# A change to a kernel

A Trainium2 kernel in raw Bass. Each change is traced through the code before it is run; then its result is given, and at the end why.

## The inputs

From the reference program:

~~~python
kernel_name = 'mk_gnn_preln_d4_gnn_r32_7fdc14'
~~~

The reference program's inputs, by name, type and shape:

~~~text
x: float32 [3125, 128]
src: int32 [53125]
dst: int32 [53125]
edge_type_8: int32 [53125]
edge_weight: float32 [53125]
L0_gnn_W1: float32 [128, 128]
L0_gnn_W2: float32 [128, 128]
L0_gnn_a_s: float32 [128]
L0_gnn_a_t: float32 [128]
L1_gnn_weight: float32 [4, 128, 128]
L1_gnn_w_comp: float32 [8, 4]
L1_gnn_root_weight: float32 [128, 128]
L1_gnn_bias: float32 [128]
L2_gnn_W1: float32 [128, 128]
L2_gnn_b1: float32 [128]
L2_gnn_g1: float32 [128]
L2_gnn_be1: float32 [128]
L2_gnn_W2: float32 [128, 128]
L2_gnn_b2: float32 [128]
L2_gnn_g2: float32 [128]
L2_gnn_be2: float32 [128]
L3_gnn_Wq1: float32 [128, 128]
L3_gnn_bq1: float32 [128]
L3_gnn_Wk1: float32 [128, 128]
L3_gnn_bk1: float32 [128]
L3_gnn_Wv1: float32 [128, 128]
L3_gnn_bv1: float32 [128]
L3_gnn_We1: float32 [1, 128]
L3_gnn_Ws1: float32 [128, 128]
L3_gnn_bs1: float32 [128]
L3_gnn_Wq2: float32 [128, 128]
L3_gnn_bq2: float32 [128]
L3_gnn_Wk2: float32 [128, 128]
L3_gnn_bk2: float32 [128]
L3_gnn_Wv2: float32 [128, 128]
L3_gnn_bv2: float32 [128]
L3_gnn_We2: float32 [1, 128]
L3_gnn_Ws2: float32 [128, 128]
L3_gnn_bs2: float32 [128]
~~~

## The kernel

This version passes the check below. Parts that the changes do not touch are left out, as marked.

~~~python
import concourse.bass as bass
from concourse import mybir
from contextlib import ExitStack
class Tally:
    def __init__(self, sem):
        self.sem, self.n, self.at = sem, 0, None
    def enter(self, i, per):
        self.at = (i, per, self.n)
    def leave(self, trips):
        _, per, start = self.at
        self.n, self.at = start + per * trips, None
    def leave_iteration(self):
        assert self.n - self.at[2] == self.at[1], (self.n - self.at[2], self.at[1])
    def step(self, instruction):
        instruction.then_inc(self.sem, 1)
        self.n += 1
        return self.value()
    def value(self):
        return self.n if self.at is None else self.at[0] * self.at[1] + self.n
def gnn_stack_kernel(nc, A, out):
    f32, bf16, i32, u32 = mybir.dt.float32, mybir.dt.bfloat16, mybir.dt.int32, mybir.dt.uint32
    ALU, ACT, AX = mybir.AluOpType, mybir.ActivationFunctionType, mybir.AxisListType
    ds = bass.ds
    N, D = A["x"].shape
    E = A["src"].shape[0]
    P = 128
    TPG, GPC = 4, 8
    TPC = TPG * GPC
    NCH = -(-E // (P * TPC))
    T = NCH * TPC
    EP = T * P
    NB = 2 * -(-(N + P) // (2 * P))
    NP = NB * P
    NPAIR = NB // 2
    NG = NCH * GPC
    SPAN = TPG * P
    R1, R2, R3 = (P * t + 1 for t in range(1, TPG))
    assert TPG == 4 and R1 * R2 * R3 < 1 << 24
    QS = 2
    FREE = GPC
    LRING = 9
    AHEAD = 4
    ONE = 8
    HEADS, HD = 4, D // 4
    NREL, NBASE = A["L1_gnn_w_comp"].shape
    BIG = 1e30
    EPS = 1e-5
    LASTROWS = N - (N // P) * P
    FULLB = N // P
    assert NP % NCH == 0 and NCH * TPC * P - E < P and TPC * HEADS == P
    ctx = ExitStack()
    with ctx:
        ctx.enter_context(nc.allow_non_contiguous_dma(reason="columns of a few vectors, and one value for each window"))
        def sb(name, shape, dt=f32):
            return ctx.enter_context(nc.sbuf_tensor(name, shape, dt))
        def sem(name):
            return ctx.enter_context(nc.semaphore(name))
        def dram(name, shape, dt=f32):
            return nc.dram_tensor(name, shape, dt).ap()
# ... lines 60 to 76 left out
        iota_j = sb("iota_window", [P, P])
        zeros_w = sb("zero_weights", [P, P], bf16)
        neg_iota_p = sb("minus_partition", [P, 1])
        ones_row = sb("ones_row", [1, P])
# ... lines 81 to 95 left out
        nbI = sb("shared_node", [1, NCH], i32)
        Sb = sb("edge_node_onehot", [P, GPC, TPG, P])
        prod = sb("query_key_products", [P, 2, TPG * D])
        msg = sb("messages", [P, 2, TPG, D])
        STa = sb("window_distance", [P, 2, TPG * P], bf16)
        ST = sb("node_edge_onehot", [P, 2, TPG * P])
# ... lines 102 to 113 left out
        SF = sb("tile_forward_max", [1, HEADS, TPC + 1])
# ... lines 115 to 152 left out
        ring4 = ring[:].rearrange("p (t w) -> p t w", w=2 * D)
        stage = Sb[:].rearrange("p g t j -> p (g t j)")
        stage2 = [stage[:, 0:1024], stage[:, 1024:2048]]
        hdT = vbuf[:, 0:NP]
        lrows = ring[:, 0:LRING * TPG * D].rearrange("p (t w) -> p t w", w=D)
        dinvT = ring[:, LRING * TPG * D:LRING * TPG * D + NP]
        W1nat, W2nat, g1nat, g2nat = (prod[:, 0, m * D:(m + 1) * D] for m in range(4))
        node_work = STa[:].rearrange("p k n -> p (k n)").bitcast(f32)
        stats, mv, exN2 = (node_work[:, NB * a:NB * (a + n)].rearrange("p (b n) -> p b n", n=n)
                           for a, n in ((0, 6), (6, 2), (8, 8)))
        extblk = msg[0:8, 0, 0:2, :]
        tmpA = msg[:, 1, 0:2, :]
        blk2 = prod[:, 0, 0:2 * P].rearrange("p (k n) -> p k n", n=P)
        basisW = prod[:, 1, :].rearrange("p (b d) -> p b d", d=D)
# ... lines 167 to 176 left out
        dst_rel = numT[0:TPC, NCH * P:2 * NCH * P].rearrange("q (c p) -> q c p", p=P)
        drow_out = msg[0:TPC].rearrange("p a t d -> p (a t d)").bitcast(bf16)[:, 0:NCH * P].rearrange("q (c p) -> q c p", p=P)
        wx = hT[:].rearrange("p (b d) -> p b d", d=D)
        QX = [ctx.enter_context(nc.psum_tensor(f"QX{i}", [P, TPG, 256], f32)) for i in range(2)]
        NU = [ctx.enter_context(nc.psum_tensor(f"NU{i}", [P, 512], f32)) for i in range(2)]
        MID = ctx.enter_context(nc.psum_tensor("MID", [P, 512], f32))
        MTB = ctx.enter_context(nc.psum_tensor("MTB", [P, 512], f32))
        EX = [MID, MTB]
        QXf = [q[:].rearrange("p t w -> p (t w)") for q in QX]
        names = """spans_ready consts_ready edges_zeroed edges_loaded dst_copied pads_stored dst_loaded x_zeroed x_loaded
            weights_in1  lanes_ready lanesT_ready  drow_stored pen_stored pen_loaded idx_ready
            wT_ready wT_used wmul_ready prep_done src_ready
            dve act_own pool_own
            k_used v_kept rows_used
            drow_in0 drow_in1 st_ready expand_done prod_done qwe_kept
            alpha_ready xT_ready scans_ready rows_ready rowscan_ready cols_ready M_ready MT_ready am_ready
            delta_ready fac_psum ident_ready wprep_done we_ready r0_ready tab_kept rescaled gsum_done lin_used p_ready fac_ready msg_ready s_ready nu_ready nu_used factors_ready
            zeroed stats_ready sqrt_done norm_ready h_row hT_psum hT_block tab_psum staged stored0 stored1
            gcn_pre_psum gcn_pre_used
# ... lines 196 to 198 left out
        S = {n: sem(n) for n in names}
        gathered = [sem(f"gathered{g}") for g in range(GPC)]
        lgathered = [sem(f"linear_gathered{g}") for g in range(LRING)]
        qwin_in = [sem(f"qwin_in{g}") for g in range(GPC)]
        NDL = 16 * (3 * HEADS + 3)
        STORES = [2, 1, 1, 1, 2, 2]
        NWEIGHTS = 6 + 2 * 10 + 4 + 6
        PER = {False: 8, True: 14}
        SBASE = [0, 4 * NG, 5 * NG, NG, 2 * NG, 3 * NG]
        STB = [16 + 16 * NPAIR * sum(STORES[:n + 1]) for n in range(6)]
        block = ctx.enter_context(nc.Block())
        ATT = [dict(k=0, H=1, table=att0_d, width=132, win=q0_d, ww=4, v0=0),
               dict(k=1, H=HEADS, table=kv_d, width=2 * D, win=q_d, ww=132, v0=D),
               dict(k=2, H=HEADS, table=kv_d, width=2 * D, win=q_d, ww=132, v0=D)]
        LIN = [dict(k=0, table=rel_d, idx=relI), dict(k=1, table=gcn_d, idx=srcI), dict(k=2, table=gcn_d, idx=srcI)]
        ORDER = ["att0", "lin0", "lin1", "lin2", "att1", "att2"]
# ... lines 215 to 217 left out
        def _(sp):
# ... lines 219 to 254 left out
            def store_tables(n, parts):
                with sp.Fori(0, NPAIR) as i:
                    for k in range(2):
                        sp.wait_ge(S["staged"], ONE + 2 * NPAIR * n + 2 * i + k + 1)
                        for m, (table, width, off) in enumerate(parts):
                            ins = sp.dma_start(table[ds((2 * i + k) * P, P), :], stage2[k][:, off:off + width])
                            ins.then_inc(S[f"stored{k}"], 16)
            def attention_inputs(a):
# ... lines 263 to 291 left out
        def _(pool):
# ... lines 293 to 303 left out
            pool.memset(pe8[:], 1.0)
            pool.memset(zeros_w[:], 0.0)
            for q in range(2):
                pool.memset(WeH8[q][:], 0.0)
# ... lines 308 to 328 left out
            def linear_gathers(n, p):
                pool.wait_ge(S["stored0"], STB[n])
                pool.wait_ge(S["stored1"], STB[n])
                for k in range(NG):
                    K = NG * p["k"] + k
                    if k >= LRING:
                        pool.wait_ge(S["rows_used"], K - LRING + 1)
                    for t in range(TPG):
                        pool.indirect_dma_start(
                            out=lrows[:, TPG * (K % LRING) + t, :], out_offset=None, in_=p["table"],
                            in_offset=bass.IndirectOffsetOnAxis(ap=p["idx"][:, TPG * k + t:TPG * k + t + 1].bitcast(u32), axis=0)
                        ).then_inc(lgathered[K % LRING], 16)
            pool.wait_ge(S["idx_ready"], 2)
            attention_gathers(0, ATT[0], ("v_kept",), (0,))
# ... lines 343 to 347 left out
        def _(act):
# ... lines 349 to 354 left out
            def load(dst, src):
                act.dma_start(dst, src).then_inc(S["weights_in1"], 16)
# ... lines 357 to 376 left out
            SC = HD ** -0.5
# ... lines 378 to 391 left out
            def deviations(m):
                act.wait_ge(S["stats_ready"], m + 1)
                act.activation(rstd[:], mv[:, :, 1], ACT.Sqrt, bias=eps_t[:]).then_inc(S["sqrt_done"], 1)
            def normed_blocks(i, k, m):
                act.wait_ge(S["hT_psum"], ONE + NB * m + 2 * i + k - 1)
                act.activation(hrow[:, k, :], xN[:, ds(2 * i + k, 1), :].rearrange("p a d -> p (a d)"), ACT.Relu,
                               bias=nbias[:, ds(2 * i + k, 1)], scale=rstd[:, ds(2 * i + k, 1)]).then_inc(S["h_row"], 1)
            def stage_table(i, k, n):
                act.wait_ge(S["tab_psum"], ONE + NB * n + 2 * i + k + 1)
                act.wait_ge(S[f"stored{k}"], (STB[n - 1] if n else 16) + i * (16 * STORES[n]))
                if n == 0:
                    act.copy(stage2[k][:, 0:132], QXf[k][:, 0:132]).then_inc(S["tab_kept"], 1)
                elif n == 1:
                    act.copy(stage2[k][:, 0:NREL * D], QXf[k][:, 0:NREL * D]).then_inc(S["staged"], 1)
                elif n in (2, 3):
                    act.activation(stage2[k][:, 0:D], QXf[k][:, 0:D], ACT.Copy,
                                   scale=dinvN[:, ds(2 * i + k, 1)]).then_inc(S["staged"], 1)
                else:
                    act.copy(stage2[k][:, 0:388], QXf[k][:, 0:388]).then_inc(S["staged"], 1)
            def norm_tables(m, n):
                deviations(m)
                act.wait_ge(S["norm_ready"], m + 1)
                for k in range(2):
                    normed_blocks(0, k, m)
                with act.Fori(0, NPAIR - 1) as i:
                    for k in range(2):
                        normed_blocks(i + 1, k, m)
                        stage_table(i, k, n)
                for k in range(2):
                    stage_table(NPAIR - 1, k, n)
            def attention(a):
# ... lines 423 to 429 left out
                def targets(c, g):
                    if g % (GPC // 2) == 0:
                        act.wait_ge(S[f"drow_in{g // (GPC // 2)}"], 16 * cb + 16 * (c + 1))
                    q = g % (GPC // 2) * TPG * P
                    act.wait_ge(S["expand_done"], ONE + b + GPC * c + g - 1)
                    own.step(act.activation(STa[:, g % 2, :], drow_sb[:, g // (GPC // 2), q:q + TPG * P], ACT.Square,
                                            bias=neg_iota_p[:]))
                    act.wait_ge(own.sem, own.value())
                    act.activation(ST[:, g % 2, :], STa[:, g % 2, :], ACT.Relu, bias=1.0, scale=-1.0
                                   ).then_inc(S["st_ready"], 1)
                def values(c, g):
                    act.wait_ge(gathered[g], gb + 16 * TPG * (c + 1))
                    if not isinstance(c, int):
                        act.wait_ge(S["msg_ready"], ONE + b + GPC * (c - 1) + g + 1)
                    act.copy(vals[:, TPG * g:TPG * g + TPG, :], rows[:, TPG * g:TPG * g + TPG, v0:v0 + vw]
                             ).then_inc(S["v_kept"], 1)
                def edge_terms(c, g):
                    act.wait_ge(S["k_used"], (a["k"] - 1) * (NG + FREE) + FREE + GPC * c + g + 1)
                    act.wait_ge(S["alpha_ready"], ONE + cb + c)
                    act.copy(qwe[:, :, TPG * g:TPG * (g + 1)].rearrange("p h t -> p t h"),
                             QX[g % 2][:, :, D:D + HEADS]).then_inc(S["qwe_kept"], 1)
                def front(c):
                    for g in range(GPC):
                        if g + 2 < GPC:
                            targets(c, g + 2)
                        values(c, g)
                        if L3 and g:
                            edge_terms(c, g - 1)
                    if L3:
                        edge_terms(c, GPC - 1)
                def exponentials(c):
                    act.wait_ge(S["am_ready"], ONE + cb + c + 1)
                    act.wait_ge(S["nu_ready"], ONE + b + GPC * c)
                    rws = H if L3 else 2
                    act.activation(pe8[:, 0:rws, :], am[:, 0:rws, :], ACT.Exp).then_inc(S["p_ready"], 1)
                    act.wait_ge(S["fac_psum"], cb + c + 1)
                    act.wait_ge(S["rescaled"], ONE + cb + c)
                    act.activation(facs[:, 0:1], MTB[:, P:P + 1], ACT.Exp)
                    ex = 8 if L3 else 3
                    act.activation(facs[0:ex, 1:2], MTB[0:ex, P + 1:P + 2], ACT.Exp).then_inc(S["fac_ready"], 1)
                for g in range(2):
                    targets(0, g)
# ... lines 472 to 481 left out
            def copy_blocks(i, k, f, src):
                b = ds((2 * i + k) * P, P)
                act.wait_ge(S["fin_psum"], ONE + NB * f + 2 * i + k - 1)
                if f in (1, 3, 4):
                    act.copy(blkT[:, k, :], hT[:, b])
                if f in (3, 4):
                    act.copy(extblk[:, k, :], extT[:, b])
                act.copy(numblk[:, k, :], src[:, b]).then_inc(S["blk_copied"], 1)
# ... lines 490 to 507 left out
            def graph_norm(j):
                act.wait_ge(S["numT_ready"], 3 + j)
                act.activation(vbuf[:, 0:N], numT[:, 0:N], ACT.Identity, accum_out=small[:, 0:1]).then_inc(S["gsum_ready"], 1)
                act.wait_ge(S["gsq_ready"], 2 * j + 1)
                act.activation(vbuf[:, 0:N], numT[:, 0:N], ACT.Square, bias=small[:, 2:3], accum_out=small[:, 3:4]
                               ).then_inc(S["gsum_ready"], 1)
                act.wait_ge(S["gsum_psum"], 2 * j + 2)
                act.activation(small[:, 4:5], MTB[:, 1:2], ACT.Sqrt, bias=eps_t[:], scale=1.0 / (N * D)).then_inc(S["sqrt_done"], 1)
                act.wait_ge(S["gsq_ready"], 2 * j + 2)
                act.activation(hT[:], numT[:], ACT.Relu, bias=small[:, 7:8], scale=small[:, 6:7]).then_inc(S["hT_all"], 1)
# ... lines 518 to 544 left out
        def _(dve):
# ... lines 546 to 548 left out
            def then(ins):
                dve.wait_ge(d.sem, d.step(ins))
            def tt(o, x, y, op):
                return dve.tensor_tensor(o, x, y, op)
# ... lines 553 to 592 left out
            then(dve.tensor_copy(srcI[:, 0:T], MID[:, 0:T]))
            dve.scalar_tensor_tensor(relI[:, 0:T], srcI[:, 0:T], float(NREL), MTB[:, 0:T], ALU.mult, ALU.add)
            dve.tensor_copy(ewP[:], QXf[0][:, 0:T])
            dve.tensor_copy(dstP[:], NU[0][:, 0:T])
            dve.tensor_copy(startP[:], NU[1][:, 0:T]).then_inc(S["idx_ready"], 2)
            dve.memset(numS[:], 0.0).then_inc(S["zeroed"], 1)
            for q in range(NBASE):
# ... lines 600 to 612 left out
            def norm_stats(m):
                for b in range(NB):
                    last = dve.bn_stats(stats[:, b, :], xN[:, b, :])
                then(last)
                for b in range(NB):
                    last = dve.bn_aggr(mv[:, b, :], stats[:, b, :])
                last.then_inc(S["stats_ready"], 1)
                dve.wait_ge(S["sqrt_done"], m + 1 + (2 if m == 3 else 0))
                then(dve.reciprocal(rstd[:], rstd[:]))
                dve.scalar_tensor_tensor(nbias[:], mv[:, :, 0], -1.0, rstd[:], ALU.mult, ALU.mult).then_inc(S["norm_ready"], 1)
            def transposed_block(i, k, m, n, to):
                dve.wait_ge(S["hT_psum"], ONE + NB * m + 2 * i + k + 1)
                if n:
                    dve.tensor_copy(hT[:, ds((2 * i + k) * P, P)], NU[k][:, 256:384])
                dve.wait_ge(S["tab_psum"], ONE + NB * n + 2 * i + k - 1)
                dve.tensor_copy(to[:, k, :], NU[k][:, 256:384]).then_inc(S["hT_block"], 1)
            def norm_tables(m, n):
                norm_stats(m)
                with dve.Fori(0, NPAIR) as i:
                    for k in range(2):
                        transposed_block(i, k, m, n, blkT)
                    if n == 0:
                        for k in range(2):
                            dve.wait_ge(S["tab_kept"], 2 * i + k + 1)
                            dve.tensor_copy(wx[:, ds(2 * i + k, 1), :].rearrange("p a d -> p (a d)"), QXf[k][:, 0:D])
                            tt(stage2[k][:, 132:133], stage2[k][:, 130:131], stage2[k][:, 131:132], ALU.max
                               ).then_inc(S["staged"], 1)
            def span_base(c, g):
                return dve.value_load(span_baseI[0:1, ds(c * GPC + g, 1)], min_val=0, max_val=N)
            def attention(a):
                b, cb, H = att_base(a), a["k"] * NCH, a["H"]
                L3 = a["k"] > 0
                LN = P
# ... lines 646 to 657 left out
                def products(c, g):
                    dve.wait_ge(S["expand_done"], ONE + b + GPC * c + g + 1)
                    dve.wait_ge(gathered[g], gb + 16 * TPG * (c + 1))
                    if g >= 2:
                        dve.wait_ge(d.sem, d.value())
                    tt(prod[:, g % 2, :].rearrange("p (t w) -> p t w", w=D), QX[g % 2][:, :, 0:D],
                       rows[:, TPG * g:TPG * g + TPG, 0:D], ALU.mult).then_inc(S["k_used"], 1)
                def head_sums(c, g):
                    dve.wait_ge(S["k_used"], kb + GPC * c + g + 1)
                    d.step(dve.tensor_reduce(
                        alphax[:, :, TPG * g:TPG * g + TPG].rearrange("p h t -> p t h"),
                        prod[:, g % 2, :].rearrange("p (t h d) -> p t h d", t=TPG, h=HEADS), AX.X, ALU.add))
                def at(x, c):
                    return x[:, c, :] if isinstance(c, int) else x[:, ds(c, 1), :].rearrange("p a d -> p (a d)")
                def softmax_factors(c, shared, ahead):
                    def onehots(g0, g1):
                        for g in range(g0, g1):
                            tt(Sb[:, g], iota_j[:].unsqueeze(1).broadcast_to([P, TPG, P]),
                               dstP[:, ds(c * TPC + TPG * g, TPG)].unsqueeze(2).broadcast_to([P, TPG, P]),
                               ALU.is_equal).then_inc(S["s_ready"], 1)
# ... lines 678 to 718 left out
                    dve.wait_ge(S["MT_ready"], cb + c + 1)
                    mt = MTB[:, 0:LN].rearrange("p (h t) -> p h t", h=HEADS)
                    last = tt(am[:, 0:H, :], alpha[:, 0:H, :], mt[:, 0:H, :], ALU.subtract)
                    if not L3:
# ... lines 723 to 725 left out
                    dl = delta[:, :, 0:H]
                    mnew = MTB[0:1, 0:LN].rearrange("p (h t) -> p h t", h=HEADS)[:, 0:H, 0].unsqueeze(1).broadcast_to([1, 2, H])
                    then(tt(dl, rin[:, 0:H, 0].unsqueeze(1).broadcast_to([1, 2, H]), mnew, ALU.subtract))
                    dve.tensor_scalar(delta_feat[:].rearrange("p (h d) -> p h d", h=H),
# ... lines 730 to 748 left out
                def add_sums(c, g, base):
                    dve.wait_ge(S["nu_ready"], ONE + b + GPC * c + g + 1)
                    dve.wait_ge(S["nu_used"], ONE + b + GPC * c + g)
                    w = ds(base, SPAN)
                    tt(numS[:, w], numS[:, w], NU[g % 2][:], ALU.add)
                    tt(extS[0:ex, w], extS[0:ex, w], EX[g % 2][0:ex, 0:SPAN], ALU.add).then_inc(S["nu_used"], 1)
                def messages(c, g):
                    dve.wait_ge(S["v_kept"], vb + GPC * c + g + 1)
                    dve.wait_ge(S["nu_ready"], ONE + b + GPC * c + max(g - 1, 0))
                    v = vals[:, TPG * g:TPG * g + TPG, 0:D].rearrange("p t (h d) -> p t h d", h=H)
                    f = pe8[:, 0:H, TPG * g:TPG * g + TPG].rearrange("p h t -> p t h").unsqueeze(3).broadcast_to([P, TPG, H, D // H])
                    tt(msg[:, g % 2].rearrange("p t (h d) -> p t h d", h=H), v, f, ALU.mult).then_inc(S["msg_ready"], 1)
                def chunk(c, ahead):
                    shared = dve.value_load(nbI[0:1, ds(c, 1)], min_val=0, max_val=N)
# ... lines 763 to 786 left out
                d.leave(NCH - 1)
                chunk(NCH - 1, False)
                dve.wait_ge(S["nu_used"], ONE + b + NG)
            def linear(p):
                for k in range(2):
                    dve.wait_ge(S[f"stored{k}"], STB[1 + p["k"]])
                def onehots(k):
                    K = NG * p["k"] + k
                    if k >= GPC:
                        dve.wait_ge(S["rows_used"], K - GPC + 1)
                    tt(Sb[:, k % GPC], iota_j[:].unsqueeze(1).broadcast_to([P, TPG, P]),
                       dstP[:, TPG * k:TPG * k + TPG].unsqueeze(2).broadcast_to([P, TPG, P]),
                       ALU.is_equal).then_inc(S["s_ready"], 1)
                for k in range(AHEAD):
                    onehots(k)
                for k in range(NG):
                    K = NG * p["k"] + k
# ... lines 804 to 810 left out
                    base = span_base(k // GPC, k % GPC)
                    dve.wait_ge(S["rows_used"], K + 1)
                    if k:
                        dve.wait_ge(S["lin_used"], K)
                    w = ds(base, SPAN)
                    tt(numS[:, w], numS[:, w], NU[k % 2][:], ALU.add).then_inc(S["lin_used"], 1)
                dve.wait_ge(S["lin_used"], NG * (p["k"] + 1))
            def extras():
                dve.wait_ge(S["ext_psum"], EXT[0] + 1)
                EXT[0] += 1
                then(dve.tensor_copy(exN[:].rearrange("p b e -> p (b e)"), MID[:, 0:8 * NB]))
            EXT = [0]
# ... lines 823 to 832 left out
            with dve.Fori(0, NPAIR) as i:
                d.enter(i, 2)
                for k in range(2):
                    b = ds(2 * i + k, 1)
                    dve.wait_ge(S["fin_psum"], ONE + 2 * i + k + 1)
                    dve.scalar_tensor_tensor(tmpA[:, k, :], wx[:, b, :].rearrange("p a d -> p (a d)"), exN2[:, b, 1], NU[k][:, 0:P],
                                             ALU.mult, ALU.add).then_inc(S["fin_used"], 1)
                    dve.wait_ge(S["fin_used"], ONE + 2 * i + k + 1)
                    xb = xN[:, b, :].rearrange("p a d -> p (a d)")
                    d.step(dve.scalar_tensor_tensor(xb, tmpA[:, k, :], exN2[:, b, 3], xb, ALU.mult, ALU.add))
                d.leave_iteration()
            d.leave(NPAIR)
            dve.wait_ge(d.sem, d.value())
            dve.wait_ge(S["deg_sqrt"], 1)
            then(dve.reciprocal(dinvN[:], dinvN[:]))
            dve.memset(numS[:], 0.0)
            dve.memset(done_mark[:], 0.0).then_inc(S["zeroed"], 1)
            norm_tables(1, 1)
            linear(LIN[0])
            dve.memset(done_mark[:], 0.0).then_inc(S["numT_ready"], 1)
            with dve.Fori(0, NPAIR) as i:
                for k in range(2):
                    xb = xN[:, ds(2 * i + k, 1), :].rearrange("p a d -> p (a d)")
                    dve.wait_ge(S["fin_psum"], ONE + NB + 2 * i + k + 1)
                    dve.scalar_tensor_tensor(xb, NU[k][:, 0:P], 0.0, xb, ALU.max, ALU.add).then_inc(S["fin_used"], 1)
            dve.wait_ge(S["fin_used"], ONE + 2 * NB)
            then(dve.memset(numS[:], 0.0))
            norm_tables(2, 2)
            def graph_layer(j):
                for q in range(13):
                    dve.wait_ge(S["gcn_pre_psum"], 13 * j + q + 1)
                    w = slice(256 * q, 256 * q + 256)
                    tt(hdT[:, w], QXf[q % 2][:, 0:256], dinvT[:, w], ALU.mult).then_inc(S["gcn_pre_used"], 1)
                linear(LIN[1 + j])
                then(tt(numT[:], numT[:], hdT, ALU.add))
                tt(numT[:], numT[:], dinvT, ALU.mult).then_inc(S["numT_ready"], 1)
                dve.wait_ge(S["gsum_ready"], 2 * j + 1)
                bc, gc, bec = (gcol[:, 3 * j + m:3 * j + m + 1] for m in range(3))
                dve.scalar_tensor_tensor(small[:, 1:2], bc, float(N), small[:, 0:1], ALU.mult, ALU.add
                                         ).then_inc(S["gsum_done"], 1)
                dve.wait_ge(S["gsum_psum"], 2 * j + 1)
                dve.scalar_tensor_tensor(small[:, 2:3], MTB[:, 0:1], -1.0 / (N * D), bc, ALU.mult, ALU.add).then_inc(S["gsq_ready"], 1)
                dve.wait_ge(S["sqrt_done"], 3 + j + 1)
                then(dve.reciprocal(small[:, 5:6], small[:, 4:5]))
                then(tt(small[:, 6:7], small[:, 5:6], gc, ALU.mult))
                dve.scalar_tensor_tensor(small[:, 7:8], small[:, 2:3], small[:, 6:7], bec, ALU.mult, ALU.add
                                         ).then_inc(S["gsq_ready"], 1)
                dve.wait_ge(S["hT_all"], j + 1)
                then(dve.memset(numS[:], 0.0))
            graph_layer(0)
            graph_layer(1)
            with dve.Fori(0, NPAIR) as i:
                for k in range(2):
                    xb = xN[:, ds(2 * i + k, 1), :].rearrange("p a d -> p (a d)")
                    dve.wait_ge(S["fin_psum"], ONE + 2 * NB + 2 * i + k + 1)
                    tt(xb, NU[k][:, 0:P], xb, ALU.add).then_inc(S["fin_used"], 1)
            dve.wait_ge(S["fin_used"], ONE + 3 * NB)
            then(dve.memset(extS[:], 0.0))
            norm_tables(3, 4)
            for j in range(2):
                attention(ATT[1 + j])
                dve.memset(done_mark[:], 0.0).then_inc(S["numT_ready"], 1)
                extras()
                then(dve.tensor_scalar(exN2[:, :, 0:4], exN[:, :, 0:4], 1e-30, None, ALU.max))
                then(dve.reciprocal(exN2[:, :, 4:8], exN2[:, :, 0:4]))
                with dve.Fori(0, NPAIR) as i:
                    d.enter(i, 2 + 2 * j)
                    for k in range(2):
                        b = ds(2 * i + k, 1)
                        dve.wait_ge(S["fin_psum"], ONE + (3 + j) * NB + 2 * i + k + 1)
                        rden = exN2[:, b, 4:8].rearrange("p a h -> p (a h)").unsqueeze(2).broadcast_to([P, HEADS, HD])
                        then(tt(tmpA[:, k, :].rearrange("p (h d) -> p h d", h=HEADS),
                                NU[k][:, 0:P].rearrange("p (h d) -> p h d", h=HEADS), rden, ALU.mult))
                        if j == 0:
                            dve.wait_ge(S["hT_psum"], ONE + 4 * NB + 2 * i + k - 1)
                            tt(hrow[:, k, :], tmpA[:, k, :], NU[k][:, P:2 * P], ALU.add).then_inc(S["h_row"], 1)
                        else:
                            then(tt(tmpA[:, k, :], tmpA[:, k, :], NU[k][:, P:2 * P], ALU.add))
                            xb = xN[:, b, :].rearrange("p a d -> p (a d)")
                            tt(xb, tmpA[:, k, :], xb, ALU.add).then_inc(S["xo_ready"], 1)
                    d.leave_iteration()
                    for k in range(2 if j == 0 else 0):
                        transposed_block(i, k, 4, 5, blk2)
                d.leave(NPAIR)
                if j == 0:
                    dve.wait_ge(S["fin_psum"], ONE + 4 * NB)
                    dve.memset(numS[:], 0.0)
                    then(dve.memset(extS[:], 0.0))
        @block.tensor
        def _(pe):
            I = ident
            for name in ("expand_done", "nu_ready", "hT_psum", "tab_psum", "fin_psum"):
                pe.sem_inc(S[name], ONE)
            def mm(o, l, r, start=True, stop=True):
                return pe.matmul(o, l, r, start=start, stop=stop)
            pe.wait_ge(S["ident_ready"], 1)
            pe.wait_ge(S["src_ready"], 2)
            for x, to in ((src_in, MID[:]), (type_in, MTB[:]), (ew_in, QXf[0])):
                for c in range(NCH):
                    last = pe.transpose(to[:, TPC * c:TPC * (c + 1)], x[:, c, :], I[0:TPC, 0:TPC])
                last.then_inc(S["lanesT_ready"], 1)
            pe.wait_ge(S["weights_in1"], 16 * NWEIGHTS)
            pe.transpose(QXf[1][:, 0:D], W1nat, I[:])
            pe.transpose(QXf[1][:, D:2 * D], g1nat, I[:])
            pe.transpose(QXf[1][:, 2 * D:3 * D], g2nat, I[:])
            mm(QXf[1][:, 3 * D:3 * D + 1], W1nat, acol[:, 0:1])
            mm(QXf[1][:, 3 * D + 1:3 * D + 2], W2nat, acol[:, 1:2])
            for q in range(2):
                last = pe.transpose(QXf[1][:, 512 + D * q:512 + D * (q + 1)], Rq[q][:, 2 * D:3 * D], I[:])
            last.then_inc(S["wT_ready"], 1)
            pe.wait_ge(S["lanes_ready"], 1)
            for x, to in ((dst_rel, NU[0][:]), (dst3[0][0:TPC], NU[1][:])):
                for c in range(NCH):
                    last = pe.transpose(to[:, TPC * c:TPC * (c + 1)], x[:, c, :], I[0:TPC, 0:TPC])
                last.then_inc(S["lanesT_ready"], 1)
            pe.wait_ge(S["wT_used"], 1)
            pe.wait_ge(S["we_ready"], 2)
            for q in range(2):
                mm(QXf[0][:, 512 + 4 * q:516 + 4 * q], wqT[:, q, :], WeH8[q][:, 4:8])
                mm(QXf[0][0:1, 520 + 4 * q:524 + 4 * q], wecol[:, 2 + q:3 + q], WeH8[q][:, 4:8])
                last = pe.transpose(QXf[0][0:8, 640 + 128 * q:768 + 128 * q], WeH8[q][:], I[:])
            last.then_inc(S["wmul_ready"], 1)
            pe.wait_ge(S["wprep_done"], 1)
            pe.wait_ge(S["idx_ready"], 2)
            pe.wait_ge(S["r0_ready"], 2)
            def transpose_row(i, k, m, n):
                pe.wait_ge(S["h_row"], ONE + NB * m + 2 * i + k + 1)
                pe.wait_ge(S["hT_block"], ONE + NB * n + 2 * i + k - 1)
                pe.transpose(NU[k][:, 256:384], hrow[:, k, :], I[:]).then_inc(S["hT_psum"], 1)
            def table_block(i, k, n, block):
                pe.wait_ge(S["hT_block"], ONE + NB * n + 2 * i + k + 1)
                pe.wait_ge(S["staged"], ONE + NB * n + 2 * i + k - 1)
                h = block[:, k, :]
                if n == 0:
                    last = mm(QXf[k][:, 0:132], h, R0[:])
                elif n == 1:
                    w = Wr[:].rearrange("p r d -> p (r d)")
                    mm(QXf[k][:, 0:512], h, w[:, 0:512])
                    last = mm(QXf[k][:, 512:1024], h, w[:, 512:1024])
                elif n in (2, 3):
                    last = mm(QXf[k][:, 0:D], h, (G1T, G2T)[n - 2][:])
                else:
                    mm(QXf[k][:, 0:388], h, Rq[n - 4][:], stop=False)
                    last = mm(QXf[k][:, 0:388], ones_row[:], bq[n - 4][:], start=False)
                last.then_inc(S["tab_psum"], 1)
            def norm_tables(m, n):
                for k in range(2):
                    transpose_row(0, k, m, n)
                with pe.Fori(0, NPAIR - 1) as i:
                    for k in range(2):
                        table_block(i, k, n, blkT)
                        transpose_row(i + 1, k, m, n)
                for k in range(2):
                    table_block(NPAIR - 1, k, n, blkT)
            pe.wait_ge(S["spans_ready"], 1)
            def offsets(c, g):
                v = pe.value_load(tile_offI[0:1, ds(c * GPC + g, 1)], min_val=0, max_val=R1 * R2 * R3 - 1)
                v2 = v // R1
                return [0, v % R1, v2 % R2, v2 // R2]
            def clear(bank, rows):
                mm(bank[0:rows, 0:SPAN], zeros_w[:, 0:rows],
                   fpen[:, 0:TPG, :].rearrange("q c p -> q (c p)"), True, False)
            def attention(a):
                b, cb, H = att_base(a), a["k"] * NCH, a["H"]
                L3 = a["k"] > 0
                LN = P
                ex = 8 if L3 else 3
                kb = (a["k"] - 1) * (NG + FREE) + FREE
                sb0 = SBASE[a["k"]]
                def expand(c, g):
                    pe.wait_ge(S["st_ready"], ONE + b + GPC * c + g + 1)
                    pe.wait_ge(qwin_in[g], 16 * TPG * cb + 16 * TPG * (c + 1))
                    if L3:
                        pe.wait_ge(S["k_used"], kb + GPC * c + max(g - 1, 0))
                        pe.wait_ge(S["qwe_kept"], ONE + (a["k"] - 1) * NG + GPC * c + max(g - 1, 0))
                    elif g == 0:
                        pe.wait_ge(S["am_ready"], ONE + cb + c)
                    for t in range(TPG):
                        to = QX[g % 2][:, t, 0:132] if L3 else QXf[0][:, 4 * (TPG * g + t):4 * (TPG * g + t) + 4]
                        last = mm(to, ST[:, g % 2, t * P:(t + 1) * P], qwin[:, g % QS, t, 0:a["ww"]])
                    last.then_inc(S["expand_done"], 1)
                def softmax_moves(c, ahead):
                    pe.wait_ge(S["alpha_ready"], ONE + cb + c + 1)
                    x = (alpha if L3 else alphax)[:].rearrange("p h t -> p (h t)")
                    pe.transpose(MID[:, 0:P], x, I[:]).then_inc(S["xT_ready"], 1)
                    pe.wait_ge(S["scans_ready"], cb + c + 1)
                    mm(MID[0:1, P:2 * P], Fs[:, P - 1:P], I[:])
                    mm(MID[0:1, 2 * P:3 * P], Bs[:, 0:1], I[:]).then_inc(S["rows_ready"], 1)
                    pe.wait_ge(S["rowscan_ready"], cb + c + 1)
                    mm(MID[:, 384:385], before_row[:], ones_row[:, 0:1])
                    mm(MID[:, 385:386], after_row[:], ones_row[:, 0:1]).then_inc(S["cols_ready"], 1)
                    pe.wait_ge(S["M_ready"], cb + c + 1)
                    pe.transpose(MTB[:, 0:P], Ms[:], I[:]).then_inc(S["MT_ready"], 1)
                    if ahead and L3:
                        expand(c + 1, 0)
                    pe.wait_ge(S["delta_ready"], cb + c + 1)
                    mm(MTB[:, P:P + 1], delta_feat[:], ones_row[:, 0:1])
                    mm(MTB[0:ex, P + 1:P + 2], (delta_ext3 if L3 else delta_ext0)[:, 0:ex], ones_row[:, 0:1]
                       ).then_inc(S["fac_psum"], 1)
                    pe.wait_ge(S["factors_ready"], cb + c + 1)
                def window_sums(c, g):
                    off = offsets(c, g)
                    pe.wait_ge(S["s_ready"], sb0 + GPC * c + g + 1)
                    pe.wait_ge(S["nu_used"], ONE + b + GPC * c + max(g - 1, 0))
                    clear(EX[g % 2], 8)
                    for t in range(TPG):
                        mm(EX[g % 2][0:ex, ds(off[t], P)], pe8[:, 0:ex, TPG * g + t], Sb[:, g, t, :], False, t == TPG - 1)
                    clear(NU[g % 2], P)
                    pe.wait_ge(S["msg_ready"], ONE + b + GPC * c + g + 1)
                    for t in range(TPG):
                        last = mm(NU[g % 2][:, ds(off[t], P)], msg[:, g % 2, t, :], Sb[:, g, t, :], False, t == TPG - 1)
                    last.then_inc(S["nu_ready"], 1)
                for g in range(GPC):
                    expand(0, g)
                with pe.Fori(0, NCH - 1) as c:
                    softmax_moves(c, True)
                    if not L3:
                        expand(c + 1, 0)
                    for g in range(GPC):
                        if g + 1 < GPC:
                            expand(c + 1, g + 1)
                        window_sums(c, g)
                softmax_moves(NCH - 1, False)
                for g in range(GPC):
                    window_sums(NCH - 1, g)
            def linear(p):
                for k in range(NG):
                    K = NG * p["k"] + k
                    off = offsets(k // GPC, k % GPC)
                    if K >= 2:
                        pe.wait_ge(S["lin_used"], K - 1)
                    clear(NU[k % 2], P)
                    pe.wait_ge(S["s_ready"], SBASE[3 + p["k"]] + k + 1)
                    pe.wait_ge(lgathered[K % LRING], 16 * TPG * (K // LRING + 1))
                    for t in range(TPG):
                        last = mm(NU[k % 2][:, ds(off[t], P)], lrows[:, TPG * (K % LRING) + t, :], Sb[:, k % GPC, t, :],
                                  False, t == TPG - 1)
                    last.then_inc(S["rows_used"], 1)
            def transposes_of_extras(j):
                pe.wait_ge(S["numT_ready"], (1, 5, 6)[j])
                for b in range(NB):
                    last = pe.transpose(MID[:, 8 * b:8 * b + 8], extT[:, b * P:(b + 1) * P], I[0:8, 0:8])
                last.then_inc(S["ext_psum"], 1)
            def finish_block(i, k, f):
                pe.wait_ge(S["blk_copied"], NB * f + 2 * i + k + 1)
                pe.wait_ge(S["fin_used"] if f < 3 else (S["h_row"] if f == 3 else S["xo_ready"]),
                           ONE + (NB * f if f < 3 else (4 * NB if f == 3 else 0)) + 2 * i + k - 1)
                if f == 3:
                    pe.wait_ge(S["hT_block"], ONE + 5 * NB + 2 * i + k - 1)
                o = NU[k][:, 0:P]
                if f in (0, 2):
                    last = pe.transpose(o, numblk[:, k, :], I[:])
                elif f == 1:
                    mm(o, numblk[:, k, :], I[:], stop=False)
                    mm(o, blkT[:, k, :], rootW[:], start=False, stop=False)
                    last = mm(o, ones_row[:], brow[:, 0, :], start=False)
                else:
                    mm(o, numblk[:, k, :], I[:], stop=False)
                    mm(o, extblk[:, k, :], WeH8T[f - 3][:], start=False)
                    o2 = NU[k][:, P:2 * P]
                    mm(o2, blkT[:, k, :], Wsk[f - 3][:], stop=False)
                    last = mm(o2, ones_row[:], brow[:, 1 + f - 3, :], start=False)
                last.then_inc(S["fin_psum"], 1)
            def self_loops(j):
                for q in range(13):
                    if q > 1:
                        pe.wait_ge(S["gcn_pre_used"], 13 * j + q - 1)
                    if q == 0:
                        pe.wait_ge(S["staged"], ONE + NB * (3 + j))
                    mm(QXf[q % 2][:, 0:256], (G1T, G2T)[j][:], hT[:, 256 * q:256 * q + 256]).then_inc(S["gcn_pre_psum"], 1)
            def graph_sums(j):
                pe.wait_ge(S["gsum_done"], j + 1)
                mm(MTB[:, 0:1], ones_f[:], small[:, 1:2]).then_inc(S["gsum_psum"], 1)
                pe.wait_ge(S["gsum_ready"], 2 * j + 2)
                mm(MTB[:, 1:2], ones_f[:], small[:, 3:4]).then_inc(S["gsum_psum"], 1)
            norm_tables(0, 0)
            attention(ATT[0])
            transposes_of_extras(0)
            with pe.Fori(0, NPAIR) as i:
                for k in range(2):
                    finish_block(i, k, 0)
            norm_tables(1, 1)
            pe.wait_ge(S["staged"], ONE + NB * 2)
            for q in range(13):
                pe.wait_ge(S["deg_sqrt"], max(q, 1))
                mm(QXf[q % 2][:, 0:256], sel_deg[:], extT[:, 256 * q:256 * q + 256]).then_inc(S["deg_psum"], 1)
            linear(LIN[0])
            with pe.Fori(0, NPAIR) as i:
                for k in range(2):
                    finish_block(i, k, 1)
            norm_tables(2, 2)
            self_loops(0)
            linear(LIN[1])
            graph_sums(0)
            with pe.Fori(0, NPAIR) as i:
                for k in range(2):
                    table_block(i, k, 3, blkT)
            self_loops(1)
            linear(LIN[2])
            graph_sums(1)
            with pe.Fori(0, NPAIR) as i:
                for k in range(2):
                    finish_block(i, k, 2)
            norm_tables(3, 4)
            attention(ATT[1])
            transposes_of_extras(1)
            with pe.Fori(0, NPAIR) as i:
                for k in range(2):
                    finish_block(i, k, 3)
                for k in range(2):
                    transpose_row(i, k, 4, 5)
                for k in range(2):
                    table_block(i, k, 5, blk2)
            attention(ATT[2])
            transposes_of_extras(2)
            with pe.Fori(0, NPAIR) as i:
                for k in range(2):
                    finish_block(i, k, 4)
def kernel(**inputs):
    import numpy as _np
    import concourse.bacc as _bacc
    from concourse import mybir as _mybir
    from concourse.bass_utils import run_bass_kernel_spmd as _run
    nc = _bacc.Bacc("TRN2", target_bir_lowering=False, num_devices=1)
    arrays, args = {}, {}
    for name, value in inputs.items():
        a = _np.ascontiguousarray(value)
        arrays[f"in_{name}_dram"] = a
        args[name] = nc.dram_tensor(f"in_{name}_dram", a.shape, _mybir.dt.from_np(a.dtype), kind="ExternalInput").ap()
    out = nc.dram_tensor("out_0_dram", inputs["x"].shape, _mybir.dt.float32, kind="ExternalOutput").ap()
    gnn_stack_kernel(nc, args, out)
    r = _run(nc, [arrays], core_ids=[0])
    return r.results[0]["out_0_dram"]
~~~

## The check

Each version is built for the chip and then run in the instruction-level simulator with its race detector on. The run must end, and the outputs must be finite and agree with the reference within bounds. A version can fail by a data race, a semaphore race, a deadlock, NaN or inf, wrong values, a read of memory that it has not written, or a refusal by the build. The simulator fills memory that was never written with NaN and refuses most reads of bytes that still belong to an earlier tile.

## Change 1, to the kernel above

~~~diff
--- before.py
+++ after.py
@@ -1040,8 +1040,8 @@
                     clear(NU[g % 2], P)
                     pe.wait_ge(S["msg_ready"], ONE + b + GPC * c + g + 1)
                     for t in range(TPG):
-                        last = mm(NU[g % 2][:, ds(off[t], P)], msg[:, g % 2, t, :], Sb[:, g, t, :], False, t == TPG - 1)
-                    last.then_inc(S["nu_ready"], 1)
+                        mm(NU[g % 2][:, ds(off[t], P)], msg[:, g % 2, t, :], Sb[:, g, t, :], False, t == TPG - 1)
+                    mm(QXf[0][:, 1023:1024], zeros_w[:], zeros_w[:, 0:1]).then_inc(S["nu_ready"], 1)
                 for g in range(GPC):
                     expand(0, g)
                 with pe.Fori(0, NCH - 1) as c:
@@ -1065,9 +1065,9 @@
                     pe.wait_ge(S["s_ready"], SBASE[3 + p["k"]] + k + 1)
                     pe.wait_ge(lgathered[K % LRING], 16 * TPG * (K // LRING + 1))
                     for t in range(TPG):
-                        last = mm(NU[k % 2][:, ds(off[t], P)], lrows[:, TPG * (K % LRING) + t, :], Sb[:, k % GPC, t, :],
-                                  False, t == TPG - 1)
-                    last.then_inc(S["rows_used"], 1)
+                        mm(NU[k % 2][:, ds(off[t], P)], lrows[:, TPG * (K % LRING) + t, :], Sb[:, k % GPC, t, :],
+                           False, t == TPG - 1)
+                    mm(MTB[:, 511:512], zeros_w[:], zeros_w[:, 0:1]).then_inc(S["rows_used"], 1)
             def transposes_of_extras(j):
                 pe.wait_ge(S["numT_ready"], (1, 5, 6)[j])
                 for b in range(NB):
~~~

### Trace

1. The hunks.
- Hunk 1, `window_sums`: the `nu_ready` increment leaves the last `NU[g % 2]` matmul. It moves to a new matmul `mm(QXf[0][:, 1023:1024], zeros_w[:], zeros_w[:, 0:1])`, with `start=True, stop=True`.
- Hunk 2, `linear`: the `rows_used` increment moves likewise, to a new matmul into `MTB[:, 511:512]`.

2. Are the new operands legal and written? `zeros_w` is `[P, P]` bf16 in SBUF, so K=128, M=128, N=1, with one fp32 PSUM column as output. `QXf[0]` has 4×256 = 1024 columns and `MTB` has 512, so both indices are in bounds. `pool.memset(zeros_w[:], 0.0)` writes the operand, and `clear` reads it earlier in the same group on TensorE.

3. Do counts and completion still hold? There is still one increment per group, so every wait value is unchanged. The Trainium skill, "PSUM — Partial Sum Buffer", states that matmuls start and complete in program order. The trailing matmul therefore completes after the four `NU` matmuls. `add_sums`, `messages` and the `lrows`/`Sb` reuse waits stay covered.

4. Which bank does hunk 1 write? `QX[0]` is `[P, 4, 256]` fp32, 4 KiB per partition, two banks. Column 1023 is t=3, w=255, in the second bank (t=2,3), on all four quadrants. Its start flag clears that bank's written-bits, not its data. The `expand` matmuls are single start/stop matmuls, so no group is open there.

5. Layer 0 (`not L3`). `expand` writes `QXf[0][:, 4*(TPG*g+t) ...]`, at most column 4×31+4 = 128, in the first bank. No printed line reads the second bank during `ATT[0]`. The layer-0 reader is left out and not guessed at.

6. Layers `ATT[1]`, `ATT[2]` (`L3`). Here `to = QX[g % 2][:, t, 0:132]` spans both banks. There are two readers:
- VectorE `products`: `QX[g % 2][:, :, 0:D]`, after `expand_done >= ONE + b + GPC*c + g + 1`; it increments `k_used`.
- ScalarE `edge_terms`: `QX[g % 2][:, :, D:D + HEADS]`, after `k_used`; it increments `qwe_kept`.

For even g both read t=2,3, the bank of column 1023.

7. TensorE order, loop trip c=0. `softmax_moves(0, True)` issues `expand(1,0)`. Then g=0 issues `expand(1,1)`, `window_sums(0,0)`; g=1 issues `expand(1,2)`, `window_sums(0,1)`; and so on.

`expand(1,g)` waits `k_used >= kb + 8 + max(g-1,0)` and `qwe_kept` at the same offset. `products(1,j)` raises `k_used` to kb+8+j+1. So `expand(1,g)` only knows that groups up to g−2 were read.
- Matmul after `window_sums(0,0)`: the last wait was in `expand(1,1)`, kb+8, covering chunk 0 only. `QX[0]` holds group (1,0), whose ScalarE read is not known done.
- After `window_sums(0,1)`: `expand(1,2)` waited kb+9 and then refilled `QX[0]` with (1,2). It incremented `expand_done`, which releases `products(1,2)`.
- After `window_sums(0,5)`: `expand(1,6)` has just refilled `QX[0]`. After `window_sums(0,7)`: the last wait was kb+14, covering up to (1,5), while (1,6) is in `QX[0]`.

8. Do the waits inside `window_sums` close it? Take g=1. It waits `s_ready`, `nu_used >= ...+0` and `msg_ready >= ...+2`, that is `messages(0,1)`.

For VectorE the answer depends on where `products(1,2)` sits against `messages(0,1)`. The body of `chunk` is left out, so that order is not settled here.

For ScalarE the printed lines suffice. `edge_terms(1,2)` waits only for `k_used` from `products(1,2)` and for `alpha_ready`, and it signals only `qwe_kept`. TensorE first waits for that value in `expand(1,4)`, issued at g=3, after the matmuls of g=1 and g=2. In `front`, `edge_terms(c,2)` is followed by `targets(c,6)` and `values(c,4)`. TensorE waits on the former at `expand(1,6)`, later still. `messages(0,1)` and `messages(0,2)` need `v_kept` of chunk 0 only.

No printed edge orders the g=2 matmul against the ScalarE read of (1,2).

9. Does a different column save it? Column 1023 overlaps neither 0:128 nor 128:132 of any t. The same page warns that two engines on one bank and quadrant collide even at disjoint columns, and it says to guard by bank. The conflict is a bank conflict.

10. Hunk 2. During `linear`, is `MTB` read? `graph_sums(j)` and the `MTB[:, 0:1]` and `MTB[:, 1:2]` reads follow `linear`, since `gsum_done` comes after the VectorE `linear`. Before `LIN[2]`, those reads precede `gsq_ready` and `hT_all`, and hence the table that `stored` gates. The last `EX[1]` read of `ATT[0]` is behind `nu_used` and `numT_ready`. No group is open in `MTB`, so this hunk is clean.

11. Weighing. Legality, counts and hunk 2 close, and values are untouched. The first fault is in `ATT[1]`, trip c=0, provided NCH ≥ 2. The new write into the second bank of `QX[0]` is unordered against the `edge_terms` reads, and possibly the `products` reads, of chunk c+1. The missing edge is structural and repeats on every trip. The forecast is a PSUM bank conflict, reported as a data race.

Verdict before the run: it fails with a data race (chance of passing: 17 in 100).

### Result

The version failed with a data race.

~~~text
PsumBankConflict: PSUM bank conflict (core 0): Activation READ(QX0) and the earlier PE WRITE(QX0) both use PSUM bank 1, partitions 0-31, and nothing orders them: the earlier instruction is PE instruction #4158 and engine Activation is only synchronized with PE instructions through #4147.
Prior Instruction I-34401 :  PE Matmult out=[dt.float32@QX0_set+1023:[[1024, 128], [1, 1]]] in=[dt.bfloat16@zero_weights_set:[[128, 128], [1, 1]], dt.bfloat16@zero_weights_set:[[128, 128], [1, 128]]] start_tensor_calc=True stop_tensor_calc=True tile_size=(128, 128) tile_position=(0, 0)  update:S[nu_ready]++1
Current Instruction I-11571 : ACT TensorCopy wait:S[alpha_ready]>=R[Activation_tmp_11526] out=[dt.float32@query_edge_term_set:[[128, 128], [1, 4], [32, 4]]] in=[dt.float32@QX0_set+128:[[1024, 128], [256, 4], [1, 4]]]  update:S[qwe_kept]++1
~~~

## Trying a fix

Step 8 found this fault: PE's write at `QX0` column 1023, updating `nu_ready`, and Activation's read from column 128, updating `qwe_kept`, share bank 1. Activation is synchronized only through #4147, before #4158. The repair needs a bank already handed over by `nu_ready` and `nu_used`: `NU[g % 2]`.

~~~diff
--- before.py
+++ after.py
@@ -1041,6 +1041,6 @@
                     pe.wait_ge(S["msg_ready"], ONE + b + GPC * c + g + 1)
                     for t in range(TPG):
-                        mm(NU[g % 2][:, ds(off[t], P)], msg[:, g % 2, t, :], Sb[:, g, t, :], False, t == TPG - 1)
-                    mm(QXf[0][:, 1023:1024], zeros_w[:], zeros_w[:, 0:1]).then_inc(S["nu_ready"], 1)
+                        mm(NU[g % 2][:, ds(off[t], P)], msg[:, g % 2, t, :], Sb[:, g, t, :], False, False)
+                    mm(NU[g % 2][:, 0:1], zeros_w[:], zeros_w[:, 0:1], False, True).then_inc(S["nu_ready"], 1)
                 for g in range(GPC):
                     expand(0, g)
~~~

The trailing matmul joins the open `NU[g % 2]` group: `clear` has written column 0, so it adds zero, and readers wait for its increment. `nu_used` guards the next use. Counts stay the same. The risk is how the simulator treats the stop flag, now on column 0 only; the old group also stopped only one window. The `MTB` matmuls in `linear` have no concurrent reader and stay. Chance of passing: 91 in 100.

The patched version passed the check.

The run confirms that both trailing matmuls can carry their increments in the simulator, with the stop flag on column 0 alone in `NU[g % 2]`; the patched version was not run on a chip. The patch cures the fault, keeps both hunks' purpose and adds no wait; it gives up only the separate bank of hunk 1. That `MTB` has no concurrent reader rested partly on left-out lines, and no run tested that hunk alone.

## Why change 1 failed

The Trainium skill, "PSUM — Partial Sum Buffer", gives the rule: two engines on one bank and quadrant collide even at disjoint columns, with an error status and wrong data for the reader. A chip would be harmed whenever the two accesses overlap (not run).

Before the change `window_sums` wrote only `EX` and `NU`; the loop's only writer of `QX[0]` was `expand`, behind its `k_used` and `qwe_kept` waits.

The trace in hindsight. Steps 8 and 9 decided it and hold: no edge joins the g=2 matmul to the `edge_terms` read, and a different column in the same bank does not help. Step 5 gives the slice's exclusive end, 128, as a column; the last column written is 127, so its bank stands. Step 8 omits an edge: `targets(1,5)` runs before `edge_terms(1,2)` and waits for `expand(1,3)`, which orders the g=1 matmul before that read. Its conclusion about the g=2 matmul stands.

The message confirms the ScalarE pair and makes NCH ≥ 2 likely. The copy's output starts at offset 0 of `qwe`, so its group is g=0, the first case listed in step 7, not the group that step 8 worked through. The `products` doubt stays open. Steps 5, 8 and 10 rested partly on left-out lines. The patched version keeps the `MTB` matmul of step 10 and passed, which agrees with that step's verdict in the simulator.

To carry over. When a change adds a marker matmul only to carry a semaphore increment, find the PSUM bank of its output column and list every other engine's access to that bank, prefetched groups included. Each one that touches a 32-partition quadrant the marker writes must be ordered against it. An unused column is not a free bank.
